# A change to a kernel

A Trainium2 kernel in raw Bass. Each change is traced through the code before it is run; then its result is given, and at the end why.

## The inputs

The reference program's inputs, by name, type and shape:

~~~text
x: float32 [16, 128, 512]
ctx_1024: float32 [16, 2048, 512]
L0_xattn_wq: float32 [512, 512]
L0_xattn_bq: float32 [512]
L0_xattn_wk: float32 [512, 512]
L0_xattn_bk: float32 [512]
L0_xattn_wv: float32 [512, 512]
L0_xattn_bv: float32 [512]
L0_xattn_wo: float32 [512, 512]
L0_xattn_bo: float32 [512]
L0_attn_in_proj_w: float32 [2048, 512]
L0_attn_conv_w: float32 [1024, 4]
L0_attn_conv_b: float32 [1024]
L0_attn_x_proj_w: float32 [64, 1024]
L0_attn_dt_proj_w: float32 [1024, 32]
L0_attn_dt_proj_b: float32 [1024]
L0_attn_A_log: float32 [1024, 16]
L0_attn_D: float32 [1024]
L0_attn_out_proj_w: float32 [512, 1024]
L0_attn_mlp_w1: float32 [2048, 512]
L0_attn_mlp_b1: float32 [2048]
L0_attn_mlp_w2: float32 [512, 2048]
L0_attn_mlp_b2: float32 [512]
L0_attn_norm1_w: float32 [512]
L0_ffn_cond: float32 [4, 2048, 256]
L0_ffn_mask: float32 [4, 2048]
L0_ffn_W_shared: float32 [512, 512]
L0_ffn_W_expert: float32 [512, 512]
L0_ffn_W_gate: float32 [512, 7]
L0_ffn_bias: float32 [512]
~~~

## The kernel

This version passes the check below. Parts that the changes do not touch are left out, as marked.

~~~python
from contextlib import ExitStack
import numpy as np
import concourse.bass as bass
from concourse import mybir
F32 = mybir.dt.float32
F32R = mybir.dt.float32r
ALU = mybir.AluOpType
ACT = mybir.ActivationFunctionType
AX = mybir.AxisListType
P = 128
LN_EPS = 1e-5
RMS_EPS = 1e-6
# ... lines 13 to 24 left out
def cross_attention(nc, x, wq_t, bq, ctx_t, wk_t, wv_t, bk, bv, bo, q_dram, attn_dram, x_dram, heads, semaphores):
# ... lines 26 to 45 left out
    T = group * queries
    assert q_steps == 4 and x.shape == (batches, queries, width)
    with ExitStack() as ctx:
# ... lines 49 to 126 left out
        def run_sync(sp):
# ... lines 128 to 138 left out
            for dst, src in ((bq_sb, bq), (bk_sb, bk), (bv_sb, bv)):
                sp.dma_start(dst[:], src).then_inc(bias_loaded, 16)
# ... lines 141 to 179 left out
            def store_last():
# ... lines 181 to 185 left out
            return store_last, wait_for_scores
# ... lines 187 to 401 left out
        def run_tensor(pe):
# ... lines 403 to 413 left out
            def project_queries(i, g):
# ... lines 415 to 417 left out
                for n, (w, a) in enumerate(((wq_hi, xn_hi), (wq_lo, xn_hi), (wq_hi, xn_lo))):
# ... lines 419 to 495 left out
            def score_tile(i, t):
# ... lines 497 to 508 left out
                for g in range(chunks):
                    for n, (k_part, q_part) in enumerate(((k_hi, q_hi), (k_hi, q_lo), (k_lo, q_hi))):
# ... lines 511 to 574 left out
            batch(batches - 1, False, True)
            def values_last():
                values(batches - 1, tiles - 1)
                sum_over_keys(batches - 1)
            return values_last
        def attention_done(eng):
            eng.wait_ge(attn_ready, (batches + 1) * chunks)
        return run_sync, run_gpsimd, run_scalar, run_vector, run_tensor, attention_done
def mamba(nc, x, attn_dram, wo_t, w_in_t, conv_w, conv_b, w_x_t, w_dt_t, dt_b, a_log, d_skip,
          w_out_t, norm_w, x1_dram, zm_dram, semaphores):
    batches, seq, width = x.shape
    inner = w_out_t.shape[0]
    taps = conv_w.shape[2]
    rank = w_dt_t.shape[0]
    states = a_log.shape[2]
    chunks, inner_chunks = width // P, inner // P
    group = 2
    steps = batches // group
    T = group * seq
    pairs = inner_chunks // 2
    SG = 2
    groups = states // SG
    units = groups * pairs
    rows = rank + 2 * states
    half = inner_chunks // 2
# ... lines 600 to 619 stand in the diff
        def sb(name, shape, dt=F32):
            return ctx.enter_context(nc.sbuf_tensor(name, shape, dt))
        def psum(name, shape):
            return ctx.enter_context(nc.psum_tensor(name, shape, F32))
        def sem(name):
            return semaphores.enter_context(nc.semaphore(name))
        xn = sb("b_xn", [P, 2, group, width])
        conv_w_sb, conv_b_sb = sb("b_conv_w", [P, inner_chunks, taps]), sb("b_conv_b", [P, inner_chunks])
        a_neg, d_sb = sb("b_a", [P, inner_chunks, states]), sb("b_d", [P, inner_chunks])
        ident = sb("b_ident", [P, P])
        zeros = sb("b_zeros", [P, SG * 2 * group])
        stats, moments = sb("b_stats", [P, group, 6]), sb("b_moments", [P, group, 2])
        eps_ln, eps_rms = sb("b_eps_ln", [P, group]), sb("b_eps_rms", [P, group])
        minus_half = sb("b_minus_half", [P, group])
        wait_taker = sb("b_wait_taker", [P, 1])
        shift_ln = sb("b_shift_ln", [P, group])
        rstd, out_rstd, mean_sq = sb("b_rstd", [P, group]), sb("b_out_rstd", [P, group]), sb("b_mean_sq", [P, group])
        wo = sb("b_wo", [P, chunks, width])
        w_in = sb("b_w_in", [P, chunks, 2 * inner])
        w_x = sb("b_w_x", [P, inner_chunks, rows])
        w_dt = sb("b_w_dt", [rank + 1, inner])
        dt_low = sb("b_dt_low", [rank + 1, T])
        attn = sb("b_attn", [P, group, chunks, P])
        x1 = sb("b_x1", [P, group, width])
        xn_t = sb("b_xn_t", [P, chunks, T])
# ... lines 645 to 651 left out
        mix = sb("b_mix", [P, group, width])
# ... lines 653 to 669 left out
        x_product, tap_ready, x_taken = sem("b_x_product"), sem("b_tap_ready"), sem("b_x_taken")
# ... lines 671 to 688 left out
                                                  sem("b_zm_stored"))
# ... lines 690 to 698 left out
        def x_bank(n):
            return n % 3
        def z_bank(n):
            return 1 if n == 0 else 2
        def on_pool(i):
            return POOL_C_LAST if i == steps - 1 else POOL_C
        def wait_for_c_product(eng, i, m):
            if m in on_pool(i):
                eng.wait_ge(y_part_pool, i * len(POOL_C) + on_pool(i).index(m) + 1)
            else:
                made = [n for n in range(m + 1) if n not in on_pool(i)]
                eng.wait_ge(y_part, i * (units - len(POOL_C)) + len(made))
# ... lines 711 to 717 left out
        def run_sync(sp, store_last, wait_for_scores, load_first):
# ... lines 719 to 734 left out
            for dst, src in ((w_x[:], w_x_t.rearrange("(k p) o -> p k o", p=P)),
                             (w_dt[0:rank, :], w_dt_t), (w_dt[rank:rank + 1, :], dt_b),
                             (a_neg[:], a_log), (d_sb[:], d_skip)):
                sp.dma_start(dst, src).then_inc(loaded, 16)
# ... lines 739 to 741 left out
            store_last()
# ... lines 743 to 761 left out
            def body(i, par, first, last):
                j = i + 1
                if not last:
                    sp.wait_ge(dt_ready, i * 2 + 1)
                    sp.dma_start(attn[:], attn_v[j]).then_inc(attn_loaded, 16)
                    sp.wait_ge(x1_stored, j * 16)
                    sp.dma_start(x1[:], x_v[j]).then_inc(x_loaded, 16)
                for g in range(groups - LATE_GROUPS, groups):
                    if not first:
                        wait_for_c_product(sp, i - 1, LAST_PAIR_AT + g)
                    load_bc(i, g)
                if not last:
                    store_x1(j)
                else:
                    sp.wait_ge(dt_ready, i * 2 + 1)
                    sp.wait_ge(z_product, steps * pairs)
                    load_first(lambda unit: sp.wait_ge(scanned, i * units + unit + 1),
                               lambda unit: sp.wait_ge(summed, i * units + unit + 1 + 4))
                if not first:
                    sp.wait_ge(zm_ready, i)
                    sp.dma_start(zm_v[i - 1], mix[:]).then_inc(zm_stored, 16)
                if not last:
                    store_bc(j)
                    for g in range(groups - LATE_GROUPS):
                        wait_for_c_product(sp, i, LAST_PAIR_AT + g)
                        load_bc(j, g)
            def finish():
                sp.wait_ge(summed, steps * units + 4)
            run_steps(sp, front, body, finish)
# ... lines 791 to 799 stand in the diff
            pool.wait_ge(ready, 1)
            pool.affine_select(out=ident[:], in_=ident[:], compare_op=ALU.not_equal, fill=1.0, base=0,
                               pattern=[[-1, P]], channel_multiplier=1).then_inc(ready, 1)
            pool.memset(eps_ln[:], LN_EPS).then_inc(ready, 1)
            pool.memset(eps_rms[:], RMS_EPS).then_inc(ready, 1)
            pool.memset(zeros[:], 0.0).then_inc(ready, 1)
            pool.memset(minus_half[:], -0.5).then_inc(ready, 1)
            pool.wait_ge(ready, 6)
            pool.memset(dt_low[rank:rank + 1, :], 1.0).then_inc(ready, 1)
            pool.wait_ge(ready, 7)
            def make_rstd(n, out, variance, eps, done):
                pool.tensor_tensor(out[:], variance, eps[:], ALU.add).then_inc(done, 1)
                pool.wait_ge(done, n * 2 + 1)
                pool.tensor_tensor(out[:], out[:], minus_half[:], ALU.pow).then_inc(done, 1)
            def norm_rstd(j):
                pool.wait_ge(moments_ready, (j + 1) * group)
                make_rstd(j, rstd, moments[:, :, 1], eps_ln, rstd_ready)
                pool.wait_ge(rstd_ready, (j + 1) * 2)
                pool.tensor_tensor(shift_ln[:], moments[:, :, 0], rstd[:], ALU.mult).then_inc(shift_ready, 1)
                pool.wait_ge(shift_ready, j * 2 + 1)
                pool.tensor_tensor(shift_ln[:], zeros[:, 0:group], shift_ln[:], ALU.subtract).then_inc(shift_ready, 1)
            def weigh_out(t):
                pool.wait_ge(out_loaded, OUT_LOADED)
                pool.wait_ge(squared, (t + 1) * group)
                make_rstd(t, out_rstd, mean_sq[:], eps_rms, out_rstd_ready)
                pool.tensor_tensor(mix[:], mix[:], norm_sb[:].unsqueeze(1).to_broadcast([P, group, width]),
                                   ALU.mult).then_inc(weighted, 1)
            def rounding_error(j, h):
                pool.wait_ge(rounded, j * 2 + h + 1)
                pool.tensor_tensor(e_neg[h], e_neg[h], e_round[h], ALU.subtract).then_inc(low_ready, 1)
# ... lines 830 to 847 left out
            def body(i, par, first, last):
                j = i + 1
                for m in range(units):
# ... lines 851 to 862 left out
                    if m == POOL_DT_U1:
                        make_dt_u(i, par, 1)
                    if m == POOL_DT_H1:
                        make_dt(i, par, 1)
                    if m == POOL_DT_U2:
                        make_dt_u(i, par, 2)
                    if m == POOL_DT_U3:
                        make_dt_u(i, par, 3)
                    if not first and m == POOL_OUT:
                        weigh_out(i - 1)
                    if not last:
                        if m == POOL_RSTD:
                            norm_rstd(j)
                        if m in POOL_LOW:
                            rounding_error(j, POOL_LOW.index(m))
# ... lines 878 to 884 left out
        def run_scalar(act, in_last_step, attention_done):
# ... lines 886 to 910 left out
            def tap(j, par, n):
                act.wait_ge(x_product, j * pairs + n + 1)
                for cc in range(2):
                    c = 2 * n + cc
                    ins = act.activation(u[:, par, c, :], work[:, x_bank(n), cc * T:(cc + 1) * T], ACT.Identity,
# ... lines 916 to 945 left out
            def exp_of_abs(j, h):
                act.wait_ge(abs_ready, j * 2 + h + 1)
                act.activation(e_neg[h], e_neg[h], ACT.Exp, scale=-1.0).then_inc(exp_ready, 1)
            def round_sum(j, h):
                act.wait_ge(exp_ready, j * 2 + h + 1)
                act.activation(e_round[h], e_neg[h], ACT.Copy, bias=1.0).then_inc(one_added, 1)
                act.wait_ge(one_added, j * 2 + h + 1)
                act.activation(e_round[h], e_round[h], ACT.Copy, bias=-1.0).then_inc(rounded, 1)
            def log(j, h):
                act.wait_ge(low_ready, j * 2 + h + 1)
                act.activation(e_round[h], e_round[h], ACT.Ln, bias=1.0).then_inc(log_ready, 1)
            def begin_sums(i, par, p):
                act.wait_ge(y_ready, i * pairs + p + 1)
                for cc in range(2):
                    c = 2 * p + cc
                    ins = act.activation(y_ps[:, cc * T:(cc + 1) * T], u[:, par, c, :], ACT.Copy, scale=d_sb[:, c:c + 1])
                ins.then_inc(y_begun, 1)
            def front(j, par):
                layernorm(j, par)
                take_turned(j)
                act.wait_ge(x_half_loaded, X_HALF_LOADED)
                for n in range(pairs):
                    tap(j, par, n)
                act.wait_ge(loaded, LOADED)
                act.activation(a_neg[:], a_neg[:], ACT.Exp).then_inc(a_ready, 1)
                silu_u(j, par)
                take_z(j, par, 0)
                take_dbc(j, True)
                take_t(j, par, 0)
                exp_of_abs(j, 0)
# ... lines 976 to 983 stand in the diff
                for m in range(units):
                    p, g = m // groups, m % groups
                    if m in Y_BEGIN:
                        if first and m == Y_BEGIN[0]:
                            attention_done(act)
                        begin_sums(i, par, p)
                    if not first or m >= 2:
                        k, n = (i, m - 2) if m >= 2 else (i - 1, units + m - 2)
                        if n in on_pool(k):
                            act.wait_ge(scanned, k * units + n + 1)
                        else:
                            wait_for_c_product(act, k, n)
                    if m % (units // 2) == 0:
                        act.wait_ge(dt_ready, i * 2 + p // 2 + 1)
                    slot = decay[:, m % 2].rearrange("p (q t) -> p q t", t=seq)
                    act.copy(slot[:, :, 0], zeros[:])
                    for s in range(SG):
                        for cc in range(2):
                            c, q = 2 * p + cc, (s * 2 + cc) * group
# ... lines 1003 to 1009 stand in the diff
                    if first:
                        if m in ACT_FIRST_Z:
                            take_z(i, par, 1 + ACT_FIRST_Z.index(m))
                    else:
                        if m == ACT_SQUARES:
                            take_squares(i - 1)
                        if m == ACT_SCALE:
                            scale_out(i - 1)
                    if last:
                        in_last_step(m)
                        continue
                    if m == ACT_XN:
                        layernorm(j, 1 - par)
                    if m == ACT_XN_T:
                        take_turned(j)
                    if m in ACT_TAP:
                        tap(j, 1 - par, ACT_TAP.index(m))
                    if m == ACT_U:
                        silu_u(j, 1 - par)
                    if m == ACT_DBC:
                        take_dbc(j, False)
                    if m in ACT_ABS:
                        take_t(j, 1 - par, ACT_ABS.index(m))
                    if m in ACT_EXP:
                        exp_of_abs(j, ACT_EXP.index(m))
                    if m in ACT_ROUND:
                        round_sum(j, ACT_ROUND.index(m))
                    if m == ACT_LOG0:
                        log(j, 0)
                    if m in ACT_Z:
                        take_z(j, 1 - par, ACT_Z.index(m))
# ... lines 1041 to 1043 left out
        def run_vector(dve, divide_last):
# ... lines 1045 to 1056 left out
            def convolve(j, par, n):
                dve.wait_ge(tap_ready, j * pairs + n + 1)
                for shift in range(1, taps):
                    for cc in range(2):
                        c = 2 * n + cc
                        out = by_batch(u[:, par, c, :])[:, :, shift:]
                        src = by_batch(work[:, x_bank(n), cc * T:(cc + 1) * T])[:, :, 0:seq - shift]
                        ins = dve.scalar_tensor_tensor(out, src, conv_w_sb[:, c, taps - 1 - shift:taps - shift], out,
# ... lines 1065 to 1068 left out
            def rounding_error(j, h):
                dve.wait_ge(rounded, j * 2 + h + 1)
                dve.tensor_tensor(e_neg[h], e_neg[h], e_round[h], ALU.subtract).then_inc(low_ready, 1)
# ... lines 1072 to 1078 left out
                dve.tensor_tensor(dt_u[:, 0:2, :], dt[:, par, 0:2, :], u[:, par, 0:2, :], ALU.mult
                                  ).then_inc(dt_u_ready, 1)
            def end_pair(i, par, p):
                dve.wait_ge(summed, i * units + (p + 1) * groups + 4)
                dve.wait_ge(gate_ready, i + 1)
                pair = slice(2 * p, 2 * p + 2)
                dve.tensor_tensor(gate[par][:, pair, :], y_ps[:].rearrange("p (c t) -> p c t", t=T),
                                  gate[par][:, pair, :], ALU.mult).then_inc(y_ready, 1)
            def add_input(t, par, last):
                dve.wait_ge(zm_stored, t * 16 + 32)
                dve.wait_ge(xn_ready, t + 1)
                if not last:
                    dve.wait_ge(dt_ready, t * 2 + 4)
                for b in range(group):
                    dve.wait_ge(out_ready, t * group + b + 1)
                    dve.tensor_tensor(mix[:, b, :], work[:, b, :], xn[:, par, b, :], ALU.add).then_inc(sum_ready, 1)
            def front(j, par):
                chain.base, chain.n = 0, 0
                for b in range(group):
                    add_heads(j, b, 2 - b)
                divide_last()
                dve.wait_ge(x_half_loaded, X_HALF_LOADED)
                for n in range(pairs):
                    convolve(j, par, n)
                dve.wait_ge(a_ready, 1)
# ... lines 1104 to 1110 stand in the diff
                chain.base, chain.n = (i + 1) * FRONT_LINKS, 0
                for m in range(units):
                    p, g = m // groups, m % groups
                    dve.wait_ge(decay_ready, i * units + m + 1)
                    dve.wait_ge(drive_ready, i * units + m + 1)
                    increments = drive[:, m % 4].rearrange("p n c t -> p (n c t)")
                    state = increments if m in on_pool(i) else decay[:, m % 2]
                    dve.tensor_tensor_scan(state, decay[:, m % 2], increments,
                                           0.0, ALU.mult, ALU.add).then_inc(scanned, 1)
                    if g == 0:
                        if p > 0:
                            end_pair(i, par, p - 1)
                        elif not first:
                            end_pair(i - 1, 1 - par, pairs - 1)
                    if m not in on_pool(i):
                        dve.wait_ge(scanned, i * units + m + 1)
                        if p == 0:
                            dve.wait_ge(bc_loaded[g], i * 32 + 32)
                        dve.tensor_tensor(drive[:, m % 4],
                                          decay[:, m % 2].rearrange("p (n c t) -> p n c t", c=2, t=T),
                                          bc[:, g, 1].unsqueeze(2).to_broadcast([P, SG, 2, T]),
# ... lines 1132 to 1137 stand in the diff
                        add_heads(j, DVE_X1.index(m), 2)
                    if m in DVE_CONV:
                        convolve(j, 1 - par, DVE_CONV.index(m))
                if not last:
                    assert chain.n == FRONT_LINKS, chain.n
            run_steps(dve, front, body, lambda: end_pair(steps - 1, 1, pairs - 1))
            return lambda: add_input(steps - 1, 1, True)
        def run_tensor(pe, values_last):
            pe.sem_inc(summed, 4)
            pe.wait_ge(ready, 7)
            pe.wait_ge(wo_loaded, WO_LOADED)
            def project_heads(j, b, first):
                if b == 0:
                    pe.wait_ge(attn_loaded, j * 16 + 16)
                    if not first:
                        pe.wait_ge(z_taken, j * pairs)
                elif not first:
                    pe.wait_ge(x1_ready, j * group + 1)
                for g in range(chunks):
                    ins = pe.matmul(work[:, 2 - b if first else 2, :], attn[:, b, g, :], wo[:, g, :], start=(g == 0),
                                    stop=(g == chunks - 1))
                ins.then_inc(o_ready, 1)
            def turn(j, par):
                pe.wait_ge(xn_ready, j + 1)
                if j >= 2:
                    pe.wait_ge(sum_ready, (j - 1) * group)
                for b in range(group):
                    for k in range(chunks):
                        ins = pe.transpose(work[:, b, k * P:(k + 1) * P], xn[:, par, b, k * P:(k + 1) * P], ident[:])
                    ins.then_inc(turned, 1)
            def project_in(bank, cc, col):
                for k in range(chunks):
# ... lines 1170 to 1183 stand in the diff
                        pe.wait_ge(x_taken, j * pairs + n + 2)
                    else:
                        pe.wait_ge(z_taken, j * pairs + n)
                ins = project_in(z_bank(n), cc, inner + (2 * n + cc) * P)
                if cc == 1:
                    ins.then_inc(z_product, 1)
            def project_x(j, par):
                pe.wait_ge(u_ready, j + 1)
                for c in range(inner_chunks):
                    ins = pe.matmul(work[0:rows, 0, 0:T], w_x[:, c], u[:, par, c, :],
                                    start=(c == 0), stop=(c == inner_chunks - 1))
                ins.then_inc(dbc_product, 1)
            def project_dt(j, h):
                if h == 0:
                    pe.wait_ge(dbc_ready, j + 1)
                    pe.wait_ge(z_taken, j * pairs + 1)
                else:
                    pe.wait_ge(t_taken, j * 2 + 1)
                for c in range(half):
                    col = (h * half + c) * P
                    ins = pe.matmul(work[:, c // 2, (c % 2) * T:(c % 2 + 1) * T], w_dt[:, col:col + P],
                                    dt_low[:], start=True, stop=True)
                ins.then_inc(dt_product, 1)
            def project_out(i, par, p, last):
                pe.wait_ge(y_ready, i * pairs + p + 2)
                if p == 0:
                    pe.wait_ge(out_loaded, OUT_LOADED)
                    pe.wait_ge(t_taken, (i + (1 if last else 2)) * 2)
                for b in range(group):
                    for c in (2 * p, 2 * p + 1):
                        ins = pe.matmul(work[:, b, :], gate[par][:, c, b * P:(b + 1) * P], w_out[:, c, :],
                                        start=(c == 0), stop=(c == inner_chunks - 1))
                    if p == pairs - 1:
                        ins.then_inc(out_ready, 1)
            def front(j, par):
                for b in range(group):
                    project_heads(j, b, True)
                values_last()
# ... lines 1222 to 1229 stand in the diff
                pe.wait_ge(loaded, LOADED)
                project_x(j, par)
                for h in range(2):
                    project_dt(j, h)
                for n in range(1, pairs):
                    for cc in range(2):
                        project_in_z(j, n, cc)
            def body(i, par, first, last):
                j = i + 1
                for m in range(units):
                    p, g = m // groups, m % groups
                    if g == 0:
                        pe.wait_ge(y_begun, i * pairs + p + 1)
                    wait_for_c_product(pe, i, m)
                    for s in range(SG):
                        ins = pe.matmul(y_ps[:], ident[:], drive[:, m % 4, s].rearrange("p c t -> p (c t)"),
                                        start=False, stop=(g == groups - 1 and s == SG - 1), skip_group_check=True)
                    ins.then_inc(summed, 1)
                    if not first and m == PE_OUT_LAST:
                        project_out(i - 1, 1 - par, pairs - 1, False)
                    if not last:
                        if m in PE_HEADS:
# ... lines 1252 to 1260 stand in the diff
                            project_dt(j, PE_DT.index(m))
                        if m in PE_IN_Z:
                            project_in_z(j, PE_IN_Z.index(m) // 2, PE_IN_Z.index(m) % 2)
                    if m in PE_OUT:
                        project_out(i, par, PE_OUT.index(m), last)
            run_steps(pe, front, body, lambda: None)
            def sum_added(eng):
                eng.wait_ge(sum_ready, steps * group)
            return lambda: project_out(steps - 1, 1, pairs - 1, True), sum_added
        return run_sync, run_gpsimd, run_scalar, run_vector, run_tensor
def feed_forward(nc, x1_dram, zm_dram, w1_t, b1, w2_t, b2, norm_w, w_gate, w_shared_t, w_expert_t, bias, out, semaphores):
    batches, _, width = x1_dram.shape
    hidden = w2_t.shape[0]
    gates = w_gate.shape[1]
    chunks, hidden_chunks = width // P, hidden // P
    group = 2
    steps = batches // group
    T = group * P
# ... lines 1279 to 1284 stand in the diff
    PE_TURN, PE_GATE, PE_SHARED, PE_EXPERT = 6, 8, (9, 12), (11, 13)
    ACT_SQUARES, ACT_XF, ACT_EXP, ACT_SCALE = 1, 7, 10, 2
    ACT_EXPERTS = (12, 13, 14, 15)
    ACT_HIGH, POOL_LOW, LATE = (8, 9, 10, 11, 12, 13, 14, 15), (14, 17, 20, 23), 25
    DVE_ADD, DVE_X2, DVE_XF, DVE_LOW, DVE_GATE, DVE_WEIGHTS, DVE_OUT = 0, 3, 5, 7, 9, 11, (11, 14)
    with ExitStack() as ctx:
        def sb(name, shape, dt=F32):
            return ctx.enter_context(nc.sbuf_tensor(name, shape, dt))
        def psum(name, shape):
            return ctx.enter_context(nc.psum_tensor(name, shape, F32))
        def sem(name):
            return semaphores.enter_context(nc.semaphore(name))
        mix = sb("c_mix", [P, group, width])
        b2_sb, norm_sb, bias_sb = sb("c_b2", [P, width]), sb("c_norm", [P, width]), sb("c_bias", [P, width])
        w_g, w_g_parts = sb("c_w_g", [P, chunks, gates]), sb("c_w_g_parts", [P, chunks, 2, 8], F32R)
        mean_sq = sb("c_mean_sq", [P, group])
        rms_rstd, rstd = sb("c_rms_rstd", [P, group]), sb("c_rstd", [P, group])
        stats, moments = sb("c_stats", [P, group, 6]), sb("c_moments", [P, group, 2])
        top = sb("c_top", [P, group, 8])
        neg_top, exps, exp_sum = sb("c_neg_top", [P, group]), sb("c_exps", [P, group, 8]), sb("c_exp_sum", [P, group])
        two, two_sum, token_weight = sb("c_two", [P, group, 2]), sb("c_two_sum", [P, group]), sb("c_tw", [P, group])
        wait_taker = sb("c_wait_taker", [P, 1])
        w1_hi = sb("c_w1_hi", [P, chunks, hidden], F32R)
        with nc.sbuf_tensor("c_w1_raw", [P, chunks, hidden], F32) as w1_raw:
            pass
        w1_lo = sb("c_w1_lo", [P, chunks, hidden], F32R)
# ... lines 1311 to 1317 left out
        with nc.sbuf_tensor("c_w2_raw", [P, hidden_chunks, width], F32) as w2_raw:
# ... lines 1319 to 1321 left out
        with nc.sbuf_tensor("c_w_s_raw", [P, chunks, width], F32) as w_s_raw:
# ... lines 1323 to 1325 left out
        with nc.sbuf_tensor("c_w_e_raw", [P, chunks, width], F32) as w_e_raw:
            pass
        w_e_lo = sb("c_w_e_lo", [P, chunks, width], F32R)
        with nc.sbuf_tensor("c_squares", [P, width], F32) as squares_raw:
# ... lines 1330 to 1332 left out
        with nc.sbuf_tensor("c_h", [P, 4, T], F32) as h:
# ... lines 1334 to 1341 left out
        ring = psum("c_ring", [P, 2, 512])
# ... lines 1343 to 1346 left out
        consts_loaded, experts_loaded = sem("c_consts_loaded"), sem("c_experts_loaded")
# ... lines 1348 to 1377 left out
        def piece_rows(n):
            return slice(n * piece, (n + 1) * piece)
        def load_w2(sp, n):
            sp.dma_start(w2_raw[:, piece_rows(n), :], w2_v[:, piece_rows(n), :]).then_inc(w2_loaded[n % 2], 16)
        def load_first(sp, wait_for_scan, wait_for_sum):
            for n in range(pieces):
                wait_for_scan(1 + n)
                if n >= 2:
                    sp.wait_ge(w1_loaded[n % 2], n // 2 * 16)
                sp.dma_start(w1_raw[:, :, piece_cols(n)], w1_v[:, :, piece_cols(n)]).then_inc(w1_loaded[n % 2], 16)
            wait_for_sum(LATE)
            sp.dma_start(b1_sb[:], b1).then_inc(b1_loaded, 16)
            sp.dma_start(zm[:, 0], zm_v[0]).then_inc(zm_loaded, 16)
            sp.wait_ge(zm_loaded, 16)
            sp.dma_start(zm[:, 1], zm_v[1]).then_inc(zm_loaded, 16)
        def high_w1(act, m):
            if m in ACT_HIGH:
                n = ACT_HIGH.index(m)
                act.wait_ge(w1_loaded[n % 2], (n // 2 + 1) * 16)
                act.copy(w1_hi[:, :, piece_cols(n)], w1_raw[:, :, piece_cols(n)]).then_inc(w1_high, 1)
        def low_w1(pool, n):
            cols = piece_cols(n)
            pool.wait_ge(w1_high, n + 1)
            pool.tensor_tensor(w1_lo[:, :, cols], w1_raw[:, :, cols], w1_hi[:, :, cols].bitcast(F32),
                               ALU.subtract).then_inc(w1_split, 1)
# ... lines 1403 to 1424 stand in the diff
                if not last:
                    sp.wait_ge(mix_ready, i * group + group)
                    sp.dma_start(zm[:, 1 - par], zm_v[i + 1]).then_inc(zm_loaded, 16)
                sp.wait_ge(ffn_taken, i * group + 1)
                sp.dma_start(out_v[i - 1], out_sb[:]).then_inc(out_stored, 16)
                sp.wait_ge(out_stored, (i + 1) * 16)
                sp.dma_start(x1[:], x1_v[i]).then_inc(x1_loaded, 16)
            run_steps(sp, body)
            for b in range(group):
                sp.wait_ge(ffn_taken, (steps - 1) * group + b + 2)
                sp.dma_start(out_v[steps - 1, :, b], out_sb[:, b]).then_inc(out_stored, 16)
            sp.wait_ge(out_stored, 16 * (steps + group))
        CONSTS_LOADED, EXPERTS_LOADED = 3 * 16, 3 * 16
        def run_gpsimd(pool, weigh_last):
            pool.memset(ident[:], 0.0).then_inc(ready, 1)
            pool.memset(eps_ln[:], LN_EPS).then_inc(ready, 1)
            pool.memset(eps_rms[:], RMS_EPS).then_inc(ready, 1)
            pool.memset(minus_half[:], -0.5).then_inc(ready, 1)
            pool.memset(logits[:], LOWEST).then_inc(ready, 1)
            pool.wait_ge(ready, 5)
            pool.affine_select(out=ident[:], in_=ident[:], compare_op=ALU.not_equal, fill=1.0, base=0,
                               pattern=[[-1, P]], channel_multiplier=1).then_inc(ready, 1)
            for n in range(len(POOL_LOW), pieces):
                low_w1(pool, n)
            def low_w2(n):
# ... lines 1450 to 1463 left out
            def low_gate():
                pool.wait_ge(w_g_split, 2)
                pool.tensor_tensor(w_g_parts[:, :, 1, 0:gates], w_g[:], w_g_parts[:, :, 0, 0:gates].bitcast(F32),
                                   ALU.subtract).then_inc(w_g_split, 1)
            def low_experts():
                for e, (raw, hi, lo) in enumerate(((w_s_raw, w_s_hi, w_s_lo), (w_e_raw, w_e_hi, w_e_lo))):
# ... lines 1470 to 1503 left out
        def run_scalar(act, take_last_squares, scale_last):
# ... lines 1505 to 1530 left out
            def high_expert(n):
                act.wait_ge(experts_loaded, EXPERTS_LOADED)
                raw, hi = ((w_s_raw, w_s_hi), (w_e_raw, w_e_hi))[n // 2]
                ks = slice(n % 2 * 2, n % 2 * 2 + 2)
                act.copy(hi[:, ks, :], raw[:, ks, :]).then_inc(experts_high, 1)
            def high_gate():
                act.wait_ge(w_g_split, 1)
                act.copy(w_g_parts[:, :, 0, 0:gates], w_g[:]).then_inc(w_g_split, 1)
# ... lines 1539 to 1541 left out
            def body(i, par, first, last):
                for m in range(hidden_chunks):
# ... lines 1544 to 1547 left out
                    if first:
                        if m % piece == 0 and m // piece + 2 < pieces:
                            high_w2(m // piece + 2)
                        if m == ACT_SCALE:
                            scale_last()
                        if m in ACT_EXPERTS:
                            high_expert(ACT_EXPERTS.index(m))
# ... lines 1555 to 1557 left out
                    if m == ACT_SQUARES:
# ... lines 1559 to 1574 left out
        def run_vector(dve, add_last_input):
# ... lines 1576 to 1666 left out
            def body(i, par, first, last):
                if not first:
                    chain.base, chain.n = (i - 1) * TAIL_LINKS, 0
                for m in range(hidden_chunks):
# ... lines 1671 to 1687 left out
                    if m in DVE_OUT:
                        finish(i - 1, DVE_OUT.index(m))
# ... lines 1690 to 1763 left out
        def run_tensor(pe, project_last_out, sum_added):
# ... lines 1765 to 1775 left out
            def first_product(i, m, first):
# ... lines 1777 to 1782 left out
                for n, (w, z) in enumerate(((w1_hi, zm_hi), (w1_lo, zm_hi), (w1_hi, zm_lo))):
# ... lines 1784 to 1787 left out
            def second_product(i, m, first):
# ... lines 1789 to 1795 left out
                for b in range(group):
                    rows = slice(b * P, (b + 1) * P)
                    for n, (a, w) in enumerate(((h_hi, w2_hi), (h_lo, w2_hi), (h_hi, w2_lo))):
# ... lines 1799 to 1819 left out
            def shared(t, b):
# ... lines 1821 to 1823 left out
                for n, (a, w) in enumerate(((xf_hi, w_s_hi), (xf_hi, w_s_lo), (xf_lo, w_s_hi))):
# ... lines 1825 to 1827 left out
            def expert(t, b):
                cols = slice(b * P, (b + 1) * P)
                for n, (a, w) in enumerate(((xf_hi, w_e_hi), (xf_hi, w_e_lo), (xf_lo, w_e_hi))):
# ... lines 1831 to 1836 left out
            def body(i, par, first, last):
                for m in range(hidden_chunks):
# ... lines 1839 to 1843 left out
                    if m == PE_TURN:
# ... lines 1845 to 1847 left out
                    if m in PE_SHARED:
                        shared(i - 1, PE_SHARED.index(m))
                    if m in PE_EXPERT:
                        expert(i - 1, PE_EXPERT.index(m))
# ... lines 1852 to 1856 left out
            def tail(t):
                def last_products(b):
                    for m in range(hidden_chunks - LAG, hidden_chunks):
                        pe.wait_ge(h_lo_ready, t * hidden_chunks + m + 1 + 4)
                        for n, (a, w) in enumerate(((h_hi, w2_hi), (h_lo, w2_hi), (h_hi, w2_lo))):
# ... lines 1862 to 1879 left out
                def products(out, b, steps_of, first, last):
                    for n, (a, w) in enumerate(steps_of):
# ... lines 1882 to 1903 left out
                expert_high(1)
                experts_rest(1)
            run_steps(pe, body)
            tail(steps - 1)
        early = load_first, first_low_w1, high_w1
        return early, (run_sync, run_gpsimd, run_scalar, run_vector, run_tensor)
def perceiver_layer(nc, i, out):
    batches, seq, width = i["x"].shape
    heads_shape = (batches, P, width // P, seq)
    q_dram = nc.dram_tensor("q_scratch", heads_shape, F32).ap()
    x_dram = nc.dram_tensor("x_scratch", (batches, seq, width), F32).ap()
    attn_dram = nc.dram_tensor("attn_scratch", heads_shape, F32).ap()
    x1_dram = nc.dram_tensor("x1_scratch", (batches, seq, width), F32).ap()
    zm_dram = nc.dram_tensor("zm_scratch", (batches, seq, width), F32).ap()
    with ExitStack() as semaphores:
        attention = cross_attention(nc, i["x"], i["xattn_wq"], i["xattn_bq"], i["ctx"], i["xattn_wk"], i["xattn_wv"],
                                    i["xattn_bk"], i["xattn_bv"], i["xattn_bo"], q_dram, attn_dram, x_dram, 16,
                                    semaphores)
        state_space = mamba(nc, x_dram, attn_dram, i["xattn_wo"], i["in_proj_w"], i["conv_w"], i["conv_b"],
                            i["x_proj_w"], i["dt_proj_w"], i["dt_proj_b"], i["A_log"], i["D"], i["out_proj_w"],
                            i["norm1_w"], x1_dram, zm_dram, semaphores)
        (load_first, first_low_w1, high_w1), mlp = feed_forward(
            nc, x1_dram, zm_dram, i["mlp_w1"], i["mlp_b1"], i["mlp_w2"], i["mlp_b2"], i["norm1_w"], i["W_gate"],
            i["W_shared"], i["W_expert"], i["bias"], out, semaphores)
        block = semaphores.enter_context(nc.Block())
# ... lines 1929 to 1937 stand in the diff
            weigh_last = state_space[1](pool, lambda m: first_low_w1(pool, m))
            mlp[1](pool, weigh_last)
        @block.scalar
        def _(act):
            attention[2](act)
            take_last_squares, scale_last = state_space[2](act, lambda m: high_w1(act, m), attention[5])
            mlp[2](act, take_last_squares, scale_last)
        @block.vector
        def _(dve):
            divide_last = attention[3](dve)
            add_last_input = state_space[3](dve, divide_last)
            mlp[3](dve, add_last_input)
        @block.tensor
        def _(pe):
            values_last = attention[4](pe)
            project_last_out, sum_added = state_space[4](pe, values_last)
            mlp[4](pe, project_last_out, sum_added)
def kernel(**inputs):
    import concourse.bacc as bacc
    from concourse.bass_utils import run_bass_kernel_spmd
    a = {name.removeprefix("L0_").removeprefix("attn_").removeprefix("ffn_"): np.asarray(v)
         for name, v in inputs.items()}
    def by_channel(v):
        return v.reshape((-1, P) + v.shape[1:]).swapaxes(0, 1)
    laid_out = {
        "x": a["x"],
# ... lines 1964 to 1984 left out
~~~

## The check

Each version is built for the chip and then run in the instruction-level simulator with its race detector on. The run must end, and the outputs must be finite and agree with the reference within bounds. A version can fail by a data race, a semaphore race, a deadlock, NaN or inf, wrong values, a read of memory that it has not written, or a refusal by the build. The simulator fills memory that was never written with NaN and refuses most reads of bytes that still belong to an earlier tile.

## Change 1, to the kernel above

~~~diff
--- before.py
+++ after.py
@@ -600,20 +600,19 @@
     LAST_PAIR_AT = units - groups
     assert seq == P and inner_chunks == 2 * chunks == 8 and rows == 64 and pairs == 4 and taps == 4
     assert steps % 2 == 0 and rank % 32 == 0
-    PE_HEADS, PE_OUT_LAST, PE_TURN, PE_X, PE_DT = (0, 2), 3, 5, 16, (18, 21)
-    PE_IN_X = (5, 7, 8, 8, 9, 9, 12, 12)
+    PE_HEADS, PE_OUT_LAST, PE_TURN, PE_IN_X, PE_X, PE_DT = (0, 2), 3, 6, (8, 9, 10, 12), 16, (18, 21)
     PE_IN_Z, PE_OUT = (13, 14, 15, 17, 22, 23, 25, 26), (27, 29, 31)
-    POOL_DT_U1, POOL_DT_H1, POOL_DT_U2, POOL_DT_U3, POOL_RSTD, POOL_OUT = 0, 3, 6, 8, 7, 11
+    POOL_DT_U1, POOL_DT_H1, POOL_DT_U2, POOL_DT_U3, POOL_RSTD, POOL_OUT = 0, 3, 6, 8, 5, 11
     POOL_LOW = (26, 31)
     POOL_DT_H0 = 30
-    ACT_LOG1, ACT_SQUARES, ACT_XN, ACT_XN_T, ACT_SCALE, ACT_TAP, ACT_U = 1, 8, 6, 7, 13, (11, 12, 14, 16), 17
+    ACT_LOG1, ACT_SQUARES, ACT_XN, ACT_XN_T, ACT_SCALE, ACT_TAP, ACT_U = 1, 8, 7, 9, 13, (11, 12, 14, 16), 17
     ACT_Z, ACT_DBC, ACT_ABS, ACT_EXP = (18, 20, 26, 29), 19, (22, 25), (23, 28)
     ACT_ROUND, ACT_LOG0, ACT_GATE = (24, 30), 27, 4
-    ACT_FIRST_Z = (0, 1, 2)
+    ACT_FIRST_Z, ACT_FIRST_LOG1 = (0, 1, 2), 3
     DVE_SUM, DVE_X1, DVE_CONV = 5, (2, 4), (11, 12, 13, 15)
     Y_BEGIN = (2, 10, 18, 26)
     LATE_GROUPS = 3
-    POOL_C, POOL_C_LAST = (10, 11, 12, 14, 17, 19), (9, 12, 26, 28)
+    POOL_C, POOL_C_LAST = (10, 11, 12, 17, 19), (9, 12, 26, 28)
     C_BEHIND = 2
     bc_dram = nc.dram_tensor("bc_scratch", (steps, 2 * states, T), F32).ap()
     with ExitStack() as ctx:
@@ -791,9 +790,10 @@
             def store_last_zm():
                 sp.wait_ge(zm_ready, steps)
                 sp.dma_start(zm_v[steps - 1], mix[:]).then_inc(zm_stored, 16)
+            def wait_for_stores():
                 sp.wait_ge(x1_stored, 16 * steps)
                 sp.wait_ge(zm_stored, 16 * (steps + 2))
-            return store_last_zm
+            return store_last_zm, wait_for_stores
         WO_LOADED, X_HALF_LOADED, Z_HALF_LOADED, LOADED, OUT_LOADED = (16 * n for n in (2, 2 + chunks, chunks, 5, 2))
         def run_gpsimd(pool, in_last_step):
             pool.memset(ident[:], 0.0).then_inc(ready, 1)
@@ -976,8 +976,6 @@
                 round_sum(j, 0)
                 take_t(j, par, 1)
                 log(j, 0)
-                exp_of_abs(j, 1)
-                round_sum(j, 1)
                 act.wait_ge(a_ready, 2)
             def body(i, par, first, last):
                 j = i + 1
@@ -1003,7 +1001,10 @@
                             ins = act.activation(slot[:, q:q + group, 1:], by_batch(dt[:, par, c, :])[:, :, 1:], ACT.Exp,
                                                  scale=a_neg[:, c, g * SG + s:g * SG + s + 1])
                     ins.then_inc(decay_ready, 1)
-                    if m == ACT_LOG1:
+                    if first and m == ACT_FIRST_LOG1 - 2:
+                        exp_of_abs(i, 1)
+                        round_sum(i, 1)
+                    if m == (ACT_FIRST_LOG1 if first else ACT_LOG1):
                         log(i, 1)
                     if m == ACT_GATE:
                         silu_gate(i, par)
@@ -1104,7 +1105,6 @@
                 dve.tensor_scalar(a_neg[:], a_neg[:], -1.0, None, ALU.mult).then_inc(a_ready, 1)
                 rounding_error(j, 0)
                 first_dt(j, par)
-                rounding_error(j, 1)
                 assert chain.n == FRONT_LINKS
             def body(i, par, first, last):
                 j = i + 1
@@ -1132,6 +1132,8 @@
                                           ALU.mult).then_inc(y_part, 1)
                     if not first and m == DVE_SUM:
                         add_input(i - 1, 1 - par, False)
+                    if first and m == 1:
+                        rounding_error(i, 1)
                     if last:
                         continue
                     if m in DVE_X1:
@@ -1170,14 +1172,14 @@
                     ins = pe.matmul(work[:, bank, cc * T:(cc + 1) * T], w_in[:, k, col:col + P],
                                     xn_t[:, k, :], start=(k == 0), stop=(k == chunks - 1))
                 return ins
-            def project_in_x(j, n, cc):
-                if n == 0 and cc == 0:
+            def project_in_x(j, n):
+                if n == 0:
                     pe.wait_ge(xn_t_ready, (j + 1) * group)
-                if n == 3 and cc == 0:
+                if n == 3:
                     pe.wait_ge(x_taken, j * pairs + 1)
-                ins = project_in(x_bank(n), cc, (2 * n + cc) * P)
-                if cc == 1:
-                    ins.then_inc(x_product, 1)
+                for cc in range(2):
+                    ins = project_in(x_bank(n), cc, (2 * n + cc) * P)
+                ins.then_inc(x_product, 1)
             def project_in_z(j, n, cc):
                 if cc == 0:
                     if n < 2:
@@ -1222,8 +1224,7 @@
                 turn(j, par)
                 pe.wait_ge(x_half_loaded, X_HALF_LOADED)
                 for n in range(pairs):
-                    for cc in range(2):
-                        project_in_x(j, n, cc)
+                    project_in_x(j, n)
                 pe.wait_ge(z_half_loaded, Z_HALF_LOADED)
                 for cc in range(2):
                     project_in_z(j, 0, cc)
@@ -1252,9 +1253,8 @@
                             project_heads(j, PE_HEADS.index(m), False)
                         if m == PE_TURN:
                             turn(j, 1 - par)
-                        for n, unit in enumerate(PE_IN_X):
-                            if unit == m:
-                                project_in_x(j, n // 2, n % 2)
+                        if m in PE_IN_X:
+                            project_in_x(j, PE_IN_X.index(m))
                         if m == PE_X:
                             project_x(j, 1 - par)
                         if m in PE_DT:
@@ -1279,6 +1279,7 @@
     LOWEST = -3.4e38
     LAG = 3
     GATES_READY = 3
+    SP_STORE_ZM = 5
     piece = 2
     pieces = hidden_chunks // piece
     assert gates == 7 and steps % 2 == 0
@@ -1403,22 +1404,24 @@
         def first_low_w1(pool, m):
             if m in POOL_LOW:
                 low_w1(pool, POOL_LOW.index(m))
-        def run_sync(sp, store_last_zm):
+        def run_sync(sp, store_last_zm, wait_for_stores):
             sp.sem_inc(out_stored, 16)
             for n in range(2):
                 load_w2(sp, n)
             for n in range(2, pieces):
                 sp.wait_ge(w2_split, n - 1)
                 load_w2(sp, n)
-            store_last_zm()
+                if n == SP_STORE_ZM:
+                    store_last_zm()
+            wait_for_stores()
+            sp.dma_start(w_s_raw[:], w_shared_t.rearrange("(k p) o -> p k o", p=P)).then_inc(experts_loaded, 16)
+            for dst, src in ((w_g[:], w_gate.rearrange("(k p) o -> p k o", p=P)),
+                             (w_e_raw[:], w_expert_t.rearrange("(k p) o -> p k o", p=P))):
+                sp.dma_start(dst, src).then_inc(experts_loaded, 16)
             for dst, src in ((b2_sb[:], b2.partition_broadcast(P)), (norm_sb[:], norm_w.partition_broadcast(P)),
                              (bias_sb[:], bias.partition_broadcast(P))):
                 sp.dma_start(dst, src).then_inc(consts_loaded, 16)
-            sp.dma_start(w_s_raw[:], w_shared_t.rearrange("(k p) o -> p k o", p=P)).then_inc(experts_loaded, 16)
             sp.dma_start(x1[:], x1_v[0]).then_inc(x1_loaded, 16)
-            for dst, src in ((w_g[:], w_gate.rearrange("(k p) o -> p k o", p=P)),
-                             (w_e_raw[:], w_expert_t.rearrange("(k p) o -> p k o", p=P))):
-                sp.dma_start(dst, src).then_inc(experts_loaded, 16)
             def body(i, par, first, last):
                 if first:
                     return
@@ -1929,9 +1932,9 @@
         @block.sync
         def _(sp):
             store_last, wait_for_scores = attention[0](sp)
-            store_last_zm = state_space[0](sp, store_last, wait_for_scores,
+            store_last_zm, wait_for_stores = state_space[0](sp, store_last, wait_for_scores,
                                            lambda *waits: load_first(sp, *waits))
-            mlp[0](sp, store_last_zm)
+            mlp[0](sp, store_last_zm, wait_for_stores)
         @block.gpsimd
         def _(pool):
             attention[1](pool)
~~~

### Trace

1. Hunks in order.
   - The schedule moves turn to PE 6, x products to 8/9/10/12, rstd to Pool 5, layernorm to ACT 7, and `take_turned` to ACT 9. It adds `ACT_FIRST_LOG1 = 3` and drops unit 14 from `POOL_C`.
   - `store_last_zm` is split and `wait_for_stores` is new (`zm_stored`, `x1_stored`).
   - The ACT front loses exp/round of half 1, and body 0 gains them at m=1 with log at m=3 (`e_neg[1]`, `e_round[1]`).
   - DVE's `rounding_error(.,1)` moves to body 0, m=1.
   - `project_in_x` handles both cc at once, and its callers follow (banks 0, 1, 2, 0).
   - The feed-forward queue stores the last zm after w2 piece 5 and loads the experts before the constants. The block wiring passes two callables.

2. Sizes. `rows == 64` and `rank % 32 == 0` are consistent with rank 32 and 16 states, giving groups = 8, pairs = 4, units = 32. The steady Pool list has 5 units and DVE takes 27. `wait_for_c_product` uses bases `i * len(POOL_C)` = 5i and `i * (units - len(POOL_C))` = 27i. For i=0, unit 12 is Pool product 3, and unit 14 is DVE product 15-3=12 (made = 0..9, 13, 14). The last step has four Pool units, but its base counts only earlier steps, so base 5(steps-1) is right. Does any earlier step use the last list? No: `on_pool` picks it only for `steps - 1`. The Pool-side loop (851 to 862) is left out and cannot be checked for a literal.

3. Unit 14 on DVE. `state` is now `decay[:, 0]`. DVE waits `scanned` at i*32+15 before multiplying into `drive[:, 2]`. ACT at m=16 refills decay slot 0 with n=14, not on Pool, so it waits for the C product rather than only the scan. PE at m=14 waits for the same `y_part`. Both readers follow the membership test.

4. Half 1 in step 0, by values. ACT front runs `take_t(j, par, 1)`. At ACT m=1, after decay 1, `exp_of_abs(0, 1)` waits `abs_ready` 2 and increments `exp_ready`. `round_sum` waits 2 and raises `rounded` to 2. DVE m=1 publishes its `y_part`, then waits `rounded` 2 and raises `low_ready` to 2. ACT m=3 `log(0, 1)` waits `low_ready` 2. Could this cycle? ACT m=1 has no slot wait, since `first` holds and m<2. ACT m=2 needs product 0 and ACT m=3 needs product 1, and DVE issues the latter before `rounding_error`. Pool's half-1 dt stands at m=3 and units 0..15 use half 0 (`p // 2` = 0), so ACT reaches the log without it. The chain ends.

5. Is PE stuck behind this? PE m=0 waits `y_begun` 1, which comes from ACT m=2. ACT m=2 needs attention finished, and `divide_last()` is in DVE's front. `take_z` at ACT 0, 1, 2 is fed by PE's front: product n=2 needs `z_taken` 2 and n=3 needs 3, from ACT 0 and 1. ACT m=1 waits for z product 3, whose PE wait of 2 is met by ACT m=0. No PE body instruction is needed.

6. Can a buffer be reused while half 1 lives longer? The storage of `e_neg` and `e_round` is left out. In steady state half 1 goes through exp at 28, `take_z` at 29, round at 30, Pool low at 31 and log at 1 of the next body, so those values already coexist with decay, drive and z traffic. In step 0, `add_input` is skipped by `not first`, and layernorm comes only at 7. `silu_gate` at 4 follows ACT's own log, which waited for DVE. No printed write overlaps these values.

7. Does `low_ready` stay unambiguous? Its increments are DVE 1, DVE 2, then Pool 3 at m=26. Pool first waits `rounded` 3, which ACT raises at m=24, after log m=3 observed `low_ready` 2. The increments are ordered.

8. Steady front work, i=1, j=2. DVE m=2 and m=4 run `add_heads`. PE b=1 at m=2 waits `x1_ready` 5, given at DVE m=2. Pool m=5 waits `moments_ready` 6, which needs DVE m=4. DVE m=4 needs drive 4, and drive 4 reuses slot 0 after sum 0. Neither depends on Pool finishing m=5. Moving rstd earlier does not close a loop.

9. PE m=6 `turn` waits `xn_ready` 3 from ACT m=7 and `sum_ready` (j-1)*2 = 2. ACT m=7 needs product 5, and DVE m=5 publishes product 5 and then `add_input(0)`, fed by PE m=3. Banks 0 and 1 therefore have both sums read before the transposes. The write of `xn[:, 1-par]` against `add_input`'s read rests on layernorm's left-out waits. Its position never supplied that order, since product 5 precedes the add on DVE just as product 4 did.

10. PE m=8 waits `xn_t_ready` 6, coming from ACT m=9. ACT m=8 squares needs `add_input` from DVE 5, and ACT m=9 needs product 7, whose drive 7 needs sum 3. PE has issued sums 0..8 by then. Squares now falls between layernorm and `take_turned`, and its scratch destination is left out. It could not have been `xn_t`, which was filled at 7 and read by later products while squares ran at 8.

11. Product banks: n=0 and n=1 follow the evacuation of banks 0 and 1 through `xn_t_ready`. n=2 uses bank 2, whose head sums were read before `x1_ready`, layernorm and turn. n=3 at PE 12 returns to bank 0 and waits `x_taken` j*4+1, given by the convolution at DVE 11 after tap at ACT 11 and product 0 at PE 8. PE 12's own sum needs Pool product 12, which should come two units behind; drive 14 needs sum 10, already made. z at 13 waits `x_taken` +2, from DVE 12. Each `x_product` increment is on the last matmul of the pair, and PE matmuls complete in order.

12. Feed-forward queue. Could the earlier store deadlock? The queue loads pieces up to 5, then waits `zm_ready` steps. ACT m=2 does `high_w2(3)` and then `scale_last`; both need pieces at most 3. Pool's final weighing must precede anything needing ACT's piece 4 at m=4, since scaling at ACT 2 consumes it. So the store wait does not need pieces 6 or 7.

13. Does an overwrite meet the store's read of `mix`? Pieces 6 and 7 may now land while it is in flight. Earlier all pieces were loaded before the store was even issued, when mix still had to be intact, so `w2_raw` cannot share its bytes. Constants, experts and x1 still follow `zm_stored` 16*(steps+2) and `x1_stored` 16*steps. Their reordering has no wait inside it, and readers of the experts and constants wait for full totals of 48. The return tuple and the three arguments match.

14. Weighing. No fault was found. The riskiest new access is DVE's `rounding_error(0, 1)` in body 0 against ACT's and Pool's use of `e_neg[1]` and `e_round[1]`. It is closed by `dve.wait_ge(rounded, j * 2 + h + 1)` and ACT's `act.wait_ge(low_ready, j * 2 + h + 1)`. The remaining doubt is the left-out Pool loop, the squares scratch and layernorm's waits. The forecast is that the version passes.

Verdict before the run: it passes the check (chance of passing: 86 in 100).

### Result

The version passed the check. It also gave the right result on a Trainium2 chip.

## Why change 1 passed

A near version failed with a data race:

~~~text
RaceCondition: Single-core race (core 0)
READ(b_mix) without proper synchronization with prior op WRITE(c_w_s_raw) that updates c_experts_loaded to 16, but this READ only waited on c_experts_loaded >= 0. Both are SDMA packets (numbered per (queue, engine) ring, over the whole run, in the order their producers registered them): prior is packets on HWDGE queue of SP (qSPDynamicHW) engines 0,1,2,3,4,5,6,7,8,9,10,11,12,13,14,15 (#348 on engine 0); current is packets on HWDGE queue of SP (qSPDynamicHW) engines 0,1,2,3,4,5,6,7,8,9,10,11,12,13,14,15 (#351 on engine 0): same ring (engine 0), but no packet from #348 up to (not including) #351 [cut]
[cut]
~~~

From that version to this one:

~~~diff
--- before.py
+++ after.py
@@ -791,7 +791,8 @@
                 sp.wait_ge(zm_ready, steps)
                 sp.dma_start(zm_v[steps - 1], mix[:]).then_inc(zm_stored, 16)
+            def wait_for_stores():
                 sp.wait_ge(x1_stored, 16 * steps)
                 sp.wait_ge(zm_stored, 16 * (steps + 2))
-            return store_last_zm
+            return store_last_zm, wait_for_stores
         WO_LOADED, X_HALF_LOADED, Z_HALF_LOADED, LOADED, OUT_LOADED = (16 * n for n in (2, 2 + chunks, chunks, 5, 2))
         def run_gpsimd(pool, in_last_step):
@@ -1279,4 +1280,5 @@
     LAG = 3
     GATES_READY = 3
+    SP_STORE_ZM = 5
     piece = 2
     pieces = hidden_chunks // piece
@@ -1403,5 +1405,5 @@
             if m in POOL_LOW:
                 low_w1(pool, POOL_LOW.index(m))
-        def run_sync(sp, store_last_zm):
+        def run_sync(sp, store_last_zm, wait_for_stores):
             sp.sem_inc(out_stored, 16)
             for n in range(2):
@@ -1410,9 +1412,11 @@
                 sp.wait_ge(w2_split, n - 1)
                 load_w2(sp, n)
+                if n == SP_STORE_ZM:
+                    store_last_zm()
+            wait_for_stores()
             sp.dma_start(w_s_raw[:], w_shared_t.rearrange("(k p) o -> p k o", p=P)).then_inc(experts_loaded, 16)
             for dst, src in ((w_g[:], w_gate.rearrange("(k p) o -> p k o", p=P)),
                              (w_e_raw[:], w_expert_t.rearrange("(k p) o -> p k o", p=P))):
                 sp.dma_start(dst, src).then_inc(experts_loaded, 16)
-            store_last_zm()
             for dst, src in ((b2_sb[:], b2.partition_broadcast(P)), (norm_sb[:], norm_w.partition_broadcast(P)),
                              (bias_sb[:], bias.partition_broadcast(P))):
@@ -1929,7 +1933,7 @@
         def _(sp):
             store_last, wait_for_scores = attention[0](sp)
-            store_last_zm = state_space[0](sp, store_last, wait_for_scores,
+            store_last_zm, wait_for_stores = state_space[0](sp, store_last, wait_for_scores,
                                            lambda *waits: load_first(sp, *waits))
-            mlp[0](sp, store_last_zm)
+            mlp[0](sp, store_last_zm, wait_for_stores)
         @block.gpsimd
         def _(pool):
~~~

The easiest place to break is the last zm store, which reads `mix` while the same SP queue goes on to load `w_s_raw`. The message reports a READ of `b_mix` unordered with a WRITE of `c_w_s_raw`, so the two names share bytes.

In the near version the `w_s_raw`, `w_g` and `w_e_raw` loads are issued first and `store_last_zm()` follows. Packet #348 against #351 likely matches that order of one load, two more loads, then the store. `sp.wait_ge(zm_ready, steps)` inside the store says nothing about `experts_loaded`, hence "only waited on c_experts_loaded >= 0". The DMA page states the deciding rule: two DMAs on one engine and queue are not ordered, and only a wait on the completion semaphore orders them. Even in strict order, that load would replace `mix` before the store reads it.

Here `store_last_zm()` is issued after w2 piece 5. `wait_for_stores()` then holds the queue at `sp.wait_ge(zm_stored, 16 * (steps + 2))` before the `w_s_raw` load, so the read has completed first. In the kernel before the change, the same wait stood inside `store_last_zm` ahead of that load. W2 pieces after 5 may land during the store. That kernel loaded every piece before the store, so `w2_raw` cannot overlap `mix`.

The trace in hindsight. The forecast was right. Step 13 decided it: it puts experts and constants behind `zm_stored` 16*(steps+2) and separates `w2_raw` from `mix` by the old order. It never asks whether `w_s_raw` shares bytes with `mix`, and step 14 names the half-1 rounding as the riskiest access instead; the near run points to the store.

Recounted: unit 14 is DVE product 12, `x1_ready` 5, `moments_ready` 6, `xn_t_ready` 6, `low_ready` 1, 2, 3.

Steps 2, 6, 9 and 10 leaned on left-out lines (the Pool loop, the storage of `e_neg`, layernorm's waits, the squares scratch). Step 12 guessed how Pool's weighing feeds `zm_ready`. The pass settles these doubts for the checker's run, and the chip run gave the right result.

To carry over. When a DMA store and loads are reordered on one queue and buffers of successive phases may share SBUF bytes, check that a wait on the store's completion semaphore stands before any load that may reuse its source. For a DMA that reads bytes an earlier DMA writes, as in the near version, place in the queue is no substitute for a wait on the earlier one's completion semaphore.
